# A change to a kernel

A Trainium2 kernel in raw Bass. Each change is traced through the code before it is run; then its result is given, and at the end why.

## The inputs

The reference program's inputs, by name, type and shape:

~~~text
x: float32 [32, 128, 128]
cond_1024: float32 [32, 128]
L0_cond_Wx: float32 [128, 512]
L0_cond_Wh: float32 [128, 512]
L0_cond_b: float32 [512]
L0_ffn_norm_weight: float32 [128]
L0_ffn_router_w: float32 [8, 128]
L0_ffn_sw1: float32 [128, 512]
L0_ffn_sb1: float32 [512]
L0_ffn_sw2: float32 [512, 128]
L0_ffn_sb2: float32 [128]
L0_ffn_ew1: float32 [8, 128, 512]
L0_ffn_eb1: float32 [8, 512]
L0_ffn_ew2: float32 [8, 512, 128]
L0_ffn_eb2: float32 [8, 128]
~~~

## The kernel

This version passes the check below.

~~~python
import concourse.bass as bass
from concourse import mybir
from contextlib import ExitStack
F32 = mybir.dt.float32
F32R = mybir.dt.float32r
I32 = mybir.dt.int32
BF16 = mybir.dt.bfloat16
F16 = mybir.dt.float16
ALU = mybir.AluOpType
ACT = mybir.ActivationFunctionType
AX = mybir.AxisListType
N = 32
T = 128
D = 128
HID = 512
E = 8
X = E + 1
KT = HID // 128
GATES = 4
GS = 128 // N
STEPS = 16
TOK = STEPS * N
NG = STEPS // GS
CHUNKS = T // STEPS
TILES = X * KT
LEAD = 4
LAG = 3
ZB = 3
OPEN = LAG + 1
WRING = 5
RING = 6
H_SCALE = 2.0 ** 12
WH_SCALE = 2.0 ** 14
WH_LEAST = 2.0 ** -40
EPS_RMS = 1e-8
EPS_TOP = 1e-6
ROW_B1 = 0
ROW_B2 = ROW_B1 + TILES
ROW_NW = ROW_B2 + X
ROW_RW = ROW_NW + 1
ROWS = ROW_RW + E
def wait(eng, sem, value):
    if not isinstance(value, int) or value > 0:
        eng.wait_ge(sem, value)
class Segment:
    def __init__(self, ffn, lstm, base, start=LEAD, lead=LEAD, last=False, has_final=True):
        self.ffn, self.lstm, self.base = ffn, lstm, base
        self.first, self.last, self.tail = ffn is None, last, lstm is None
        self.has_final = has_final
        self.start, self.end = start, STEPS + lead
        self.before = STEPS + start
        self.steps = range(start, self.end)
        self.stats_at, self.scale_at = (None, None) if self.tail else (STEPS, STEPS + 1)
        later = 0 if self.first else 1
        self.take_stats_at, self.take_scale_at = (None, None) if self.tail else (STEPS + later, STEPS + 1 + later)
        self.spare = []
        if self.first:
            self.spare += ["x_first", "params"]
        for l in self.steps:
            if self.transposes_x(l):
                self.spare.append("x_next")
            if l == self.stats_at:
                self.spare.append("stats")
            if l == self.scale_at:
                self.spare.append("scale")
            if l == start + 2 and has_final:
                self.spare.append("final")
            if l == start + 1 and ffn is not None:
                self.spare.append("comb")
    def tiles_at(self, l):
        if self.ffn is None or l < self.start:
            return range(0)
        n = self.end - self.start
        return range(TILES * (l - self.start) // n, TILES * (l - self.start + 1) // n)
    def first_layer(self, l):
        return [j + LAG for j in self.tiles_at(l) if OPEN <= j + LAG < TILES]
    def held_back(self, l):
        return [j for j in self.first_layer(l)[-1:] if j < TILES - 1]
    def beside(self, l):
        return self.held_back(l - 1) + ([2] if self.ffn is not None and l == self.start else [])
    def taken_on(self, l):
        opened = range(3, OPEN) if self.ffn is not None and l == self.start else []
        return [*opened, *(j for j in self.first_layer(l) if j not in self.held_back(l))]
    def weighed_at(self, l):
        return [j // KT - 1 for j in self.tiles_at(l) if j >= KT and j % KT == 0]
    def opens(self, l):
        return not self.tail and l == self.end - 1
    def has_step(self, l):
        return not self.tail and not (self.last and l >= STEPS)
    def transposes_x(self, l):
        return not self.tail and not self.last and l == STEPS - GS
    def starts_gates(self, l):
        return not self.tail and l % GS == 1 and not (self.last and l // GS + 1 >= NG)
    def primes(self, l):
        k = l // GS + 1
        if self.tail or (self.last and k >= NG) or l % GS not in (2, 3):
            return None
        return k, range(0, 2) if l % GS == 2 else range(2, GATES)
    def use(self, name):
        return self.base + self.spare.index(name)
    def step(self, l):
        return self.lstm * STEPS + l
def adaln_ffn_kernel(nc, x, cond, Wx, Wh, b, nw, rw, sw1, sb1, sw2, sb2, ew1, eb1, ew2, eb2, out):
    ctx = ExitStack()
    with ctx:
        def sb(name, shape, dt=F32):
            return ctx.enter_context(nc.sbuf_tensor(name, shape, dt))
        def ps(name):
            return ctx.enter_context(nc.psum_tensor(name, [128, 512], F32))
        def sem(name):
            return ctx.enter_context(nc.semaphore(name))
        x_chunk = sb("x_chunk", [128, GS, D])
        x_t = sb("x_t", [D, TOK])
        x_res = sb("x_res", [128, GS, D])
        out_sb = sb("out_sb", [128, GS, D])
        wx_raw, wh_raw = sb("wx_raw", [D, GATES * D]), sb("wh_raw", [D, GATES * D])
        wx, wh = sb("wx", [D, GATES * D]), sb("wh", [D, GATES * D])
        wh_parts = sb("wh_parts", [D, 2, GATES * D], F16)
        row_max, wh_max = sb("row_max", [D, 1]), sb("wh_max", [D, 1])
        wh_top = sb("wh_top", [D, 1])
        wh_top_inv = sb("wh_top_inv", [D, 1])
        unit = sb("unit", [D, 5])
        b_cols = sb("b_cols", [128, GATES])
        opener = sb("opener", [128, 512], F16)
        gates = [sb(f"gates{s}", [128, GATES + 1, N]) for s in range(2)]
        uv = sb("uv", [128, 2, N])
        tanh_c = sb("tanh_c", [128, N])
        o_scaled = sb("o_scaled", [128, N])
        hs = sb("hs", [128, (STEPS + LEAD) * N])
        h_a, h_b = sb("h_a", [128, (STEPS + LEAD) * N], F16), sb("h_b", [128, (STEPS + LEAD) * N], F16)
        rw_parts = sb("rw_parts", [128, 3, E], BF16)
        rw_rest = sb("rw_rest", [128, 2, E])
        h_sq = sb("h_sq", [128, TOK])
        params_in = sb("params_in", [ROWS, D])
        params = sb("params", [D, ROWS])
        given = sb("given", [N + GATES, D])
        h_init = sb("h_init", [128, N])
        nw_scaled = sb("nw_scaled", [128, 1])
        rw_scaled = sb("rw_scaled", [128, E])
        ident, ones = sb("ident", [128, 128]), sb("ones", [128, 1])
        before = sb("before", [128, E, E])
        minus_half = sb("minus_half", [128, NG])
        stats = sb("stats", [128, NG, 1 + 3 * E])
        raw_logits = sb("raw_logits", [128, NG, E])
        var, rms = sb("var", [128, NG]), sb("rms", [128, NG])
        logits, probs = sb("logits", [128, NG, E]), sb("probs", [128, NG, E])
        above, equal = sb("above", [128, NG, E, E]), sb("equal", [128, NG, E, E])
        rank, chosen = sb("rank", [128, NG, E]), sb("chosen", [128, NG, E])
        total, total_inv = sb("total", [128, NG]), sb("total_inv", [128, NG])
        comb = sb("comb", [128, E, NG])
        comb_rows = sb("comb_rows", [E * NG, 128])
        comb_bc = sb("comb_bc", [128, E, TOK])
        xn = sb("xn", [128, TOK])
        xn_hi, xn_lo = sb("xn_hi", [128, TOK], F32R), sb("xn_lo", [128, TOK], F32R)
        w_raw = [sb(f"w_raw{x_}", [128, 2, HID]) for x_ in range(WRING)]
        w_hi = sb("w_hi", [128, X, 2, HID], F32R)
        w_lo = sb("w_lo", [128, X, 2, HID], F32R)
        h_full = [sb(f"h_full{s}", [128, TOK]) for s in range(RING)]
        h_hi = [sb(f"h_hi{s}", [128, TOK], F32R) for s in range(RING)]
        h_lo = [sb(f"h_lo{s}", [128, TOK], F32R) for s in range(RING)]
        weighted = [sb(f"weighted{s}", [128, TOK]) for s in range(2)]
        acc = sb("acc", [128, TOK])
        summed = sb("summed", [128, TOK])
        gate_ps = [ps(f"gate_ps{s}") for s in range(2)]
        z_ps = [ps(f"z_ps{s}") for s in range(ZB)]
        eo_ps = [ps(f"eo_ps{s}") for s in range(2)]
        spare_ps = ps("spare_ps")
        s_consts = sem("consts")
        s_const_step = sem("const_step")
        s_params_in = sem("params_in_dma")
        s_wx_in, s_wh_in = sem("wx_dma"), sem("wh_dma")
        s_w = [sem(f"w_dma{x_}") for x_ in range(X)]
        s_x = sem("x_chunk_dma")
        s_given_in = sem("given_dma")
        s_res = sem("x_res_dma")
        s_out = sem("out_dma")
        s_setup_ps = sem("setup_transposed")
        s_opened = sem("gate_banks_opened")
        s_zero_c = sem("cell_zeroed")
        s_bcols = sem("b_cols_done")
        s_given = sem("h_init_done")
        s_bias = sem("bias_in_bank")
        s_params = sem("params_done")
        s_row_max = sem("row_max_done")
        s_unit = sem("unit_done")
        s_wx = sem("wx_scaled")
        s_spare = sem("spare_written")
        s_spare_read = sem("spare_read")
        s_gates = sem("gates_summed")
        s_gates_act = sem("gates_tanh")
        s_uv = sem("uv_done")
        s_c = sem("cell_done")
        s_tanh_c = sem("tanh_c_done")
        s_o = sem("o_scaled_done")
        s_ha = sem("h_a_done")
        s_hs = sem("hs_done")
        s_wh = sem("wh_split")
        s_h = sem("h_done")
        s_w_hi = sem("w_hi_done")
        s_w_split = sem("w_split_done")
        s_z = sem("z_done")
        s_hf = sem("h_full_done")
        s_hi = sem("h_hi_done")
        s_lo = sem("h_lo_done")
        s_l2 = sem("h_used")
        s_wt = sem("weighted_done")
        s_acc = sem("acc_done")
        s_sq = sem("h_sq_done")
        s_copied = sem("lead_copied")
        s_raw = sem("raw_logits_done")
        s_var = sem("var_done")
        s_rms = sem("rms_done")
        s_logits = sem("logits_done")
        s_probs = sem("probs_done")
        s_route = sem("route_step")
        s_xhi = sem("xn_hi_done")
        s_xlo = sem("xn_lo_done")
        s_comb = sem("comb_done")
        s_masked = sem("ties_masked")
        s_row = sem("comb_rows_dma")
        s_bc = [sem(f"comb_bc_dma{s}") for s in range(2)]
        ROUTE = 7
        UNITS = 9
        UNIT_WH, UNIT_WH_HALF, UNIT_WX, UNIT_WX_HALF, UNIT_TANH = range(5)
        WH_STEPS = 3
        PARAM_STEPS = 7
        block = ctx.enter_context(nc.Block())
        FIRST_LEAD = 2
        intro = Segment(None, 0, 0, start=0, lead=FIRST_LEAD, has_final=False)
        early = Segment(0, 1, len(intro.spare), start=FIRST_LEAD, has_final=False)
        loop_base = early.base + len(early.spare)
        loop_uses = len(Segment(1, 2, 0).spare)
        LOOP_END = CHUNKS - 2
        def looped(i):
            return Segment(i, i + 1, (i - 1) * loop_uses + loop_base)
        late = Segment(CHUNKS - 2, CHUNKS - 1, loop_base + (LOOP_END - 1) * loop_uses, last=True)
        outro = Segment(CHUNKS - 1, None, late.base + len(late.spare))
        FINAL_USE = outro.base + len(outro.spare)
        def run(eng, segment):
            segment(intro)
            segment(early)
            with eng.Fori(1, LOOP_END) as i:
                segment(looped(i))
            segment(late)
            segment(outro)
        comb_dram = nc.dram_tensor("comb_scratch", (CHUNKS, E * TOK), F32, kind="Internal").ap()
        def by_step(tile):
            return tile[:, :].rearrange("p (g t n) -> p g t n", g=NG, t=GS)
        def by_group(tile):
            return tile[:, :].rearrange("p (t n g) -> p g t n", t=GS, n=N)
        x_by_chunk = x.rearrange("n (c g t) d -> c n g (t d)", g=NG, t=GS)
        out_by_chunk = out.rearrange("n (c g t) d -> c n g (t d)", g=NG, t=GS)
        @block.sync
        def _(sp):
            def load_x(c):
                sp.dma_start(x_chunk[:, :, :].rearrange("p t d -> p (t d)"), x_by_chunk[c]).then_inc(s_x, 16)
            def load_residual(c):
                sp.dma_start(x_res[:, :, :].rearrange("p t d -> p (t d)"), x_by_chunk[c]).then_inc(s_res, 16)
            def store(c):
                sp.dma_start(out_by_chunk[c], out_sb[:, :, :].rearrange("p t d -> p (t d)")).then_inc(s_out, 16)
            rows = [(ROW_B1, sb1.rearrange("(j p) -> j p", p=128)), (ROW_B1 + KT, eb1.rearrange("e (j p) -> (e j) p", p=128)),
                    (ROW_B2, sb2.rearrange("(a p) -> a p", a=1)), (ROW_B2 + 1, eb2),
                    (ROW_NW, nw.rearrange("(a p) -> a p", a=1)), (ROW_RW, rw)]
            sp.dma_start(given[0:N, :], cond).then_inc(s_given_in, 16)
            sp.dma_start(given[N:, :], b.rearrange("(g p) -> g p", p=128)).then_inc(s_given_in, 16)
            load_x(0)
            for r, src in rows:
                sp.dma_start(params_in[r:r + src.shape[0], :], src).then_inc(s_params_in, 16)
            def load_expert(n):
                w1, w2 = (sw1, sw2) if n == 0 else (ew1[n - 1], ew2[n - 1])
                sp.dma_start(w_raw[n % WRING][:, 0, :], w1).then_inc(s_w[n], 16)
                sp.dma_start(w_raw[n % WRING][:, 1, :].rearrange("p (j o) -> p j o", j=KT),
                             w2.rearrange("(j p) o -> p j o", p=128)).then_inc(s_w[n], 16)
            for n in range(WRING):
                load_expert(n)
            def segment(g):
                if not g.tail and not g.last:
                    sp.wait_ge(s_spare, g.use("x_first") + 1 if g.first else g.base)
                    load_x(g.lstm + 1)
                for l in g.steps:
                    if l == g.start + 1 and g.ffn is not None:
                        sp.wait_ge(s_spare_read, g.use("comb") + 1)
                        sp.dma_start(comb_dram[g.ffn].rearrange("(r t) -> r t", t=128), comb_rows[:, :]).then_inc(s_row, 16)
                        sp.wait_ge(s_row, (g.ffn + 1) * 16)
                        for half in range(2):
                            wait(sp, s_wt, g.ffn * X - (0 if half else E // 2))
                            sp.dma_start(comb_bc[:, half * E // 2:(half + 1) * E // 2, :].rearrange("p e t -> p (e t)"),
                                         comb_dram[g.ffn, half * E // 2 * TOK:(half + 1) * E // 2 * TOK].partition_broadcast(128)
                                         ).then_inc(s_bc[half], 16)
                    if l == g.start + 2 and g.ffn is not None:
                        if g.has_final:
                            sp.wait_ge(s_spare_read, g.use("final") + 1)
                            store(g.ffn - 1)
                        load_residual(g.ffn)
                    n = WRING + l // 2 - 1
                    if g.first and l % 2 == 0 and WRING <= n < X:
                        sp.wait_ge(s_w_split, 2 * (n - WRING + 1))
                        load_expert(n)
            run(sp, segment)
            sp.wait_ge(s_spare_read, FINAL_USE + 1)
            store(CHUNKS - 1)
            sp.wait_ge(s_out, 16 * CHUNKS)
        @block.gpsimd
        def _(pool):
            count = [0]
            def ordered(ins):
                count[0] += 1
                ins.then_inc(s_const_step, 1)
                pool.wait_ge(s_const_step, count[0])
            nc.gpsimd.memset(opener[:, :], 0.0).then_inc(s_consts, 1)
            ordered(nc.gpsimd.memset(ident[:, :], 0.0))
            nc.gpsimd.affine_select(out=ident[:, :], in_=ident[:, :], compare_op=ALU.not_equal, fill=1.0, base=0,
                                    pattern=[[-1, 128]], channel_multiplier=1).then_inc(s_consts, 1)
            nc.gpsimd.memset(ones[:, :], 1.0)
            ordered(nc.gpsimd.memset(before[:, :, :], 1.0))
            ordered(nc.gpsimd.affine_select(out=before[:, :, :], in_=before[:, :, :], compare_op=ALU.is_gt,
                                            fill=0.0, base=0, pattern=[[1, E], [-1, E]], channel_multiplier=0))
            nc.gpsimd.memset(minus_half[:, :], -0.5).then_inc(s_consts, 1)
            pool.wait_ge(s_consts, 3)
            def segment(g):
                for l in g.steps:
                    if l == g.take_stats_at:
                        pool.wait_ge(s_var, g.lstm + 1)
                        nc.gpsimd.tensor_tensor(rms[:, :], var[:, :], minus_half[:, :], ALU.pow).then_inc(s_rms, 1)
                        pool.wait_ge(s_rms, g.lstm + 1)
                        pool.wait_ge(s_raw, g.lstm + 1)
                        nc.gpsimd.tensor_tensor(logits[:, :, :], raw_logits[:, :, :],
                                                rms[:, :].unsqueeze(2).broadcast_to([128, NG, E]), ALU.mult).then_inc(s_logits, 1)
                    for n in g.weighed_at(l):
                        if n > 0:
                            pool.wait_ge(s_wt, g.ffn * X + n + 1)
                            wait(pool, s_acc, g.ffn * E + n - 1)
                            nc.gpsimd.tensor_tensor(acc[:, :], acc[:, :], weighted[n % 2][:, :], ALU.add).then_inc(s_acc, 1)
                    if l == g.end - 1 and g.ffn is not None and not g.tail:
                        pool.wait_ge(s_wt, (g.ffn + 1) * X)
                        pool.wait_ge(s_acc, (g.ffn + 1) * E - 1)
                        if g.has_final:
                            pool.wait_ge(s_spare, g.use("final") + 1)
                        nc.gpsimd.tensor_tensor(by_group(summed), by_step(acc), by_step(weighted[(X - 1) % 2]), ALU.add).then_inc(s_acc, 1)
                    if l == g.take_scale_at:
                        pool.wait_ge(s_route, g.lstm * ROUTE + 2)
                        nc.gpsimd.tensor_tensor(equal[:, :, :, :], equal[:, :, :, :],
                                                before[:, :, :].unsqueeze(1).broadcast_to([128, NG, E, E]), ALU.mult).then_inc(s_masked, 1)
                        pool.wait_ge(s_masked, g.lstm * 2 + 1)
                        nc.gpsimd.tensor_tensor(above[:, :, :, :], above[:, :, :, :], equal[:, :, :, :], ALU.add).then_inc(s_masked, 1)
            run(pool, segment)
        @block.scalar
        def _(act):
            act.dma_start(wh_raw[:, :], Wh).then_inc(s_wh_in, 16)
            act.dma_start(wx_raw[:, :], Wx).then_inc(s_wx_in, 16)
            act.wait_ge(s_consts, 2)
            nc.scalar.mul(gates[0][:, GATES, :], ident[:, 0:N], 0.0).then_inc(s_zero_c, 1)
            def evacuate_x(use):
                act.wait_ge(s_spare, use + 1)
                nc.scalar.copy(by_step(x_t), by_group(spare_ps)).then_inc(s_spare_read, 1)
            def start_gates(group):
                nc.scalar.copy(gate_ps[group % 2][:, :].rearrange("p (g c) -> p g c", g=GATES),
                               b_cols[:, :].unsqueeze(2).broadcast_to([128, GATES, 128])).then_inc(s_bias, 1)
            evacuate_x(intro.use("x_first"))
            act.wait_ge(s_wx_in, 16)
            act.wait_ge(s_unit, UNITS)
            S = (GATES - 1) * D
            nc.scalar.mul(wx[:, 0:S], wx_raw[:, 0:S], unit[:, UNIT_WX_HALF:UNIT_WX_HALF + 1])
            nc.scalar.mul(wx[:, S:], wx_raw[:, S:], unit[:, UNIT_WX:UNIT_WX + 1]).then_inc(s_wx, 1)
            act.wait_ge(s_opened, 1)
            act.wait_ge(s_bcols, 1)
            start_gates(0)
            def squares(g, k):
                act.wait_ge(s_hs, g.step(GS * (k + 1)))
                if k == 0 and not g.first:
                    act.wait_ge(s_copied, g.lstm)
                cols = slice(k * 128, (k + 1) * 128)
                nc.scalar.activation(h_sq[:, cols], hs[:, cols], ACT.Square).then_inc(s_sq, 1)
            def relu(c, j):
                J = c * TILES + j
                act.wait_ge(s_z, J + 1)
                wait(act, s_l2, J - RING + 1)
                bias = params[:, ROW_B1 + j:ROW_B1 + j + 1]
                if j % 2 == 0:
                    nc.scalar.activation(h_hi[j % RING][:, :], z_ps[j % ZB][:, :], ACT.Relu, bias=bias)
                nc.scalar.activation(h_full[j % RING][:, :], z_ps[j % ZB][:, :], ACT.Relu, bias=bias).then_inc(s_hf, 1)
            def segment(g):
                for l in g.steps:
                    if g.has_step(l):
                        s = g.step(l)
                        act.wait_ge(s_gates, s + 1)
                        nc.scalar.activation(gates[l % 2][:, 0:GATES, :],
                                             gate_ps[(l // GS) % 2][:, :].rearrange("p (g t n) -> p g t n", g=GATES, n=N)[:, :, l % GS, :],
                                             ACT.Tanh, scale=unit[:, UNIT_TANH:UNIT_TANH + 1]).then_inc(s_gates_act, 1)
                    if not g.tail and (l == STEPS or (l % GS == 2 and GS < l < STEPS)):
                        squares(g, l // GS - 1)
                    if g.starts_gates(l):
                        start_gates(l // GS + 1)
                    for j in g.beside(l):
                        relu(g.ffn, j)
                    if g.opens(l) and not g.first:
                        relu(g.lstm, 0)
                    if g.has_step(l):
                        act.wait_ge(s_c, s + 1)
                        nc.scalar.activation(tanh_c[:, :], gates[(l + 1) % 2][:, GATES, :], ACT.Tanh, scale=0.5).then_inc(s_tanh_c, 1)
                    if g.first and l < 2 * X:
                        n, w = l // 2, l % 2
                        act.wait_ge(s_w[n], 32)
                        nc.scalar.copy(w_hi[:, n, w, :], w_raw[n % WRING][:, w, :]).then_inc(s_w_hi, 1)
                    if g.transposes_x(l):
                        evacuate_x(g.use("x_next"))
                    for j in g.taken_on(l):
                        relu(g.ffn, j)
                    if l == g.scale_at:
                        act.wait_ge(s_logits, g.lstm + 1)
                        nc.scalar.activation(probs[:, :, :], logits[:, :, :], ACT.Sigmoid).then_inc(s_probs, 1)
                    if g.opens(l):
                        for j in range(0 if g.first else 1, 2):
                            relu(g.lstm, j)
            run(act, segment)
        @block.vector
        def _(dve):
            def chain(sem):
                n = [0]
                def step(ins):
                    n[0] += 1
                    ins.then_inc(sem, 1)
                    dve.wait_ge(sem, n[0])
                    return n[0]
                return step
            S = (GATES - 1) * D
            dve.wait_ge(s_wh_in, 16)
            nc.vector.tensor_reduce(row_max[:, :], wh_raw[:, :], AX.X, ALU.max, apply_absolute_value=True).then_inc(s_row_max, 1)
            dve.wait_ge(s_setup_ps, 1)
            scale = chain(s_unit)
            scale(nc.vector.tensor_reduce(wh_max[:, :], eo_ps[0][:, 0:128], AX.X, ALU.max))
            scale(nc.vector.tensor_scalar(row_max[:, :], wh_max[:, :], WH_LEAST, None, ALU.max))
            scale(nc.vector.tensor_scalar(wh_top[:, :].bitcast(I32), row_max[:, :].bitcast(I32), 0x7F800000, None, ALU.bitwise_and))
            scale(nc.vector.reciprocal(wh_top_inv[:, :], wh_top[:, :]))
            for column, factor in ((UNIT_WH, WH_SCALE), (UNIT_WH_HALF, WH_SCALE / 2), (UNIT_WX, WH_SCALE * H_SCALE),
                                   (UNIT_WX_HALF, WH_SCALE * H_SCALE / 2)):
                nc.vector.tensor_scalar(unit[:, column:column + 1], wh_top_inv[:, :], factor, None, ALU.mult).then_inc(s_unit, 1)
            nc.vector.tensor_scalar(unit[:, UNIT_TANH:UNIT_TANH + 1], wh_top[:, :], 1.0 / (WH_SCALE * H_SCALE), None, ALU.mult).then_inc(s_unit, 1)
            dve.wait_ge(s_unit, UNITS)
            dve.wait_ge(s_setup_ps, 2)
            nc.vector.tensor_scalar(b_cols[:, 0:GATES - 1], eo_ps[1][:, N:N + GATES - 1], unit[:, UNIT_WX_HALF:UNIT_WX_HALF + 1], None, ALU.mult)
            nc.vector.tensor_scalar(b_cols[:, GATES - 1:], eo_ps[1][:, N + GATES - 1:N + GATES], unit[:, UNIT_WX:UNIT_WX + 1], None, ALU.mult).then_inc(s_bcols, 1)
            param_step = chain(s_params)
            wh_step = chain(s_wh)
            nc.vector.tensor_scalar(wh[:, 0:S], wh_raw[:, 0:S], unit[:, UNIT_WH_HALF:UNIT_WH_HALF + 1], None, ALU.mult)
            wh_step(nc.vector.tensor_scalar(wh[:, S:], wh_raw[:, S:], unit[:, UNIT_WH:UNIT_WH + 1], None, ALU.mult))
            nc.vector.tensor_scalar(h_init[:, :], eo_ps[1][:, 0:N], H_SCALE, None, ALU.mult).then_inc(s_given, 1)
            dve.wait_ge(s_wh, 1)
            wh_step(nc.vector.tensor_copy(wh_parts[:, 0, :], wh[:, :]))
            nc.vector.tensor_tensor(wh_parts[:, 1, :], wh[:, :], wh_parts[:, 0, :], ALU.subtract).then_inc(s_wh, 1)
            def prepare_params(l):
                if l == 1:
                    dve.wait_ge(s_spare, intro.use("params") + 1)
                    nc.vector.tensor_copy(params[:, :], spare_ps[:, 0:ROWS]).then_inc(s_spare_read, 1)
                    dve.wait_ge(s_spare_read, intro.use("params") + 1)
                    param_step(nc.vector.tensor_scalar(nw_scaled[:, :], params[:, ROW_NW:ROW_NW + 1], 1.0 / H_SCALE, None, ALU.mult))
                if l == 2:
                    param_step(nc.vector.tensor_scalar(rw_scaled[:, :], params[:, ROW_RW:ROW_RW + E], nw_scaled[:, 0:1], None, ALU.mult))
                    param_step(nc.vector.tensor_copy(rw_parts[:, 0, :], rw_scaled[:, :]))
                if l == 3:
                    param_step(nc.vector.tensor_tensor(rw_rest[:, 0, :], rw_scaled[:, :], rw_parts[:, 0, :], ALU.subtract))
                    param_step(nc.vector.tensor_copy(rw_parts[:, 1, :], rw_rest[:, 0, :]))
                if l == 4:
                    param_step(nc.vector.tensor_tensor(rw_rest[:, 1, :], rw_rest[:, 0, :], rw_parts[:, 1, :], ALU.subtract))
                    last = param_step(nc.vector.tensor_copy(rw_parts[:, 2, :], rw_rest[:, 1, :]))
                    assert last == PARAM_STEPS
            def split(c, j):
                J = c * TILES + j
                dve.wait_ge(s_hf, J + 1)
                if j % 2:
                    nc.vector.tensor_copy(h_hi[j % RING][:, :], h_full[j % RING][:, :]).then_inc(s_hi, 1)
                    dve.wait_ge(s_hi, c * (TILES // 2) + j // 2 + 1)
                nc.vector.tensor_tensor(h_lo[j % RING][:, :], h_full[j % RING][:, :],
                                        h_hi[j % RING][:, :].bitcast(F32), ALU.subtract).then_inc(s_lo, 1)
            def weigh(c, n):
                dve.wait_ge(s_l2, c * TILES + (n + 1) * KT)
                b2 = params[:, ROW_B2 + n:ROW_B2 + n + 1]
                if n == 0:
                    nc.vector.tensor_scalar(acc[:, :], eo_ps[0][:, :], b2, None, ALU.add).then_inc(s_wt, 1)
                else:
                    dve.wait_ge(s_bc[(n - 1) // (E // 2)], (c + 1) * 16)
                    wait(dve, s_acc, c * E + n - 2)
                    nc.vector.scalar_tensor_tensor(weighted[n % 2][:, :], eo_ps[n % 2][:, :], b2, comb_bc[:, n - 1, :],
                                                   ALU.add, ALU.mult).then_inc(s_wt, 1)
            def final(ffn, use):
                dve.wait_ge(s_spare, use + 1)
                dve.wait_ge(s_res, 16 * (ffn + 1))
                wait(dve, s_out, 16 * ffn)
                nc.vector.tensor_tensor(out_sb[:, :, :], spare_ps[:, :].rearrange("p (t d) -> p t d", t=GS),
                                        x_res[:, :, :], ALU.add).then_inc(s_spare_read, 1)
            def split_xn(g):
                c = g.lstm
                dve.wait_ge(s_spare_read, g.use("scale") + 1)
                wait(dve, s_z, c * TILES)
                nc.vector.tensor_copy(xn_hi[:, :], xn[:, :]).then_inc(s_xhi, 1)
                dve.wait_ge(s_xhi, c + 1)
                nc.vector.tensor_tensor(xn_lo[:, :], xn[:, :], xn_hi[:, :].bitcast(F32), ALU.subtract).then_inc(s_xlo, 1)
            def compare(c):
                dve.wait_ge(s_probs, c + 1)
                other = probs[:, :, :].unsqueeze(2).broadcast_to([128, NG, E, E])
                own = probs[:, :, :].unsqueeze(3).broadcast_to([128, NG, E, E])
                nc.vector.tensor_tensor(above[:, :, :, :], other, own, ALU.is_gt).then_inc(s_route, 1)
                nc.vector.tensor_tensor(equal[:, :, :, :], other, own, ALU.is_equal).then_inc(s_route, 1)
            def choose(c):
                n = [2]
                def ordered(ins):
                    n[0] += 1
                    ins.then_inc(s_route, 1)
                    dve.wait_ge(s_route, c * ROUTE + n[0])
                dve.wait_ge(s_masked, (c + 1) * 2)
                ordered(nc.vector.tensor_reduce(rank[:, :, :], above[:, :, :, :], AX.X, ALU.add))
                ordered(nc.vector.scalar_tensor_tensor(chosen[:, :, :], rank[:, :, :], 1.5, probs[:, :, :], ALU.is_lt, ALU.mult))
                ordered(nc.vector.tensor_reduce(total[:, :], chosen[:, :, :], AX.X, ALU.add))
                ordered(nc.vector.tensor_scalar(total_inv[:, :], total[:, :], EPS_TOP, None, ALU.add))
                ordered(nc.vector.reciprocal(total[:, :], total_inv[:, :]))
                nc.vector.tensor_tensor(comb[:, :, :].rearrange("p e g -> p g e"), chosen[:, :, :],
                                        total[:, :].unsqueeze(2).broadcast_to([128, NG, E]), ALU.mult).then_inc(s_comb, 1)
                assert n[0] == ROUTE
            def take_spare(g, l):
                if l == g.take_stats_at:
                    dve.wait_ge(s_spare, g.use("stats") + 1)
                    nc.vector.tensor_copy(stats[:, :, :], spare_ps[:, 0:NG * (1 + 3 * E)].rearrange("p (g k) -> p g k", g=NG)).then_inc(s_spare_read, 1)
                    dve.wait_ge(s_spare_read, g.use("stats") + 1)
                    nc.vector.tensor_scalar(var[:, :], stats[:, :, 0], 1.0 / (D * H_SCALE * H_SCALE), EPS_RMS, ALU.mult, ALU.add).then_inc(s_var, 1)
                    nc.vector.tensor_reduce(raw_logits[:, :, :], stats[:, :, 1:].rearrange("p g (k e) -> p g e k", k=3),
                                            AX.X, ALU.add).then_inc(s_raw, 1)
                if l == g.take_scale_at:
                    dve.wait_ge(s_spare, g.use("scale") + 1)
                    nc.vector.scalar_tensor_tensor(xn[:, :], hs[:, 0:TOK], nw_scaled[:, 0:1], spare_ps[:, :], ALU.mult, ALU.mult).then_inc(s_spare_read, 1)
            def segment(g):
                for l in g.steps:
                    if not g.first:
                        take_spare(g, l)
                    if g.has_step(l):
                        s, now, nxt = g.step(l), gates[l % 2], gates[(l + 1) % 2]
                        dve.wait_ge(s_gates_act, s + 1)
                        if g.first and l == 0:
                            dve.wait_ge(s_zero_c, 1)
                        wait(dve, s_c, s)
                        nc.vector.scalar_tensor_tensor(uv[:, :, :], now[:, 0:2, :], 1.0, now[:, 3:5, :], ALU.add, ALU.mult).then_inc(s_uv, 1)
                        dve.wait_ge(s_uv, s + 1)
                        nc.vector.scalar_tensor_tensor(nxt[:, GATES, :], uv[:, 1, :], 0.5, uv[:, 0, :], ALU.mult, ALU.add).then_inc(s_c, 1)
                        nc.vector.tensor_scalar(o_scaled[:, :], now[:, 2, :], 1.0, H_SCALE / 2, ALU.add, ALU.mult).then_inc(s_o, 1)
                    for j in g.beside(l):
                        split(g.ffn, j)
                    if l == g.end - 1 and g.ffn is not None:
                        weigh(g.ffn, X - 1)
                    if g.opens(l) and not g.first:
                        split(g.lstm, 0)
                    if g.has_step(l):
                        dve.wait_ge(s_tanh_c, s + 1)
                        dve.wait_ge(s_o, s + 1)
                        cols = slice(l * N, (l + 1) * N)
                        nc.vector.tensor_tensor(h_a[:, cols], o_scaled[:, :], tanh_c[:, :], ALU.mult).then_inc(s_ha, 1)
                        nc.vector.tensor_tensor(hs[:, cols], o_scaled[:, :], tanh_c[:, :], ALU.mult).then_inc(s_hs, 1)
                        dve.wait_ge(s_hs, s + 1)
                        nc.vector.tensor_tensor(h_b[:, cols], hs[:, cols], h_a[:, cols], ALU.subtract).then_inc(s_h, 1)
                    if g.first:
                        take_spare(g, l)
                    if l == g.start + 2 and g.has_final:
                        final(g.ffn - 1, g.use("final"))
                    if g.first:
                        prepare_params(l)
                    if g.first and l < 2 * X:
                        n, w = l // 2, l % 2
                        dve.wait_ge(s_w_hi, l + 1)
                        nc.vector.tensor_tensor(w_lo[:, n, w, :], w_raw[n % WRING][:, w, :], w_hi[:, n, w, :].bitcast(F32), ALU.subtract).then_inc(s_w_split, 1)
                    if l == g.start + 1 and g.ffn is not None:
                        dve.wait_ge(s_spare, g.use("comb") + 1)
                        nc.vector.tensor_copy(comb_rows[:, :], spare_ps[0:E * NG, 0:128]).then_inc(s_spare_read, 1)
                    for j in g.taken_on(l):
                        split(g.ffn, j)
                    if l == g.take_scale_at:
                        split_xn(g)
                        compare(g.lstm)
                    if l == g.start and not g.first and not g.tail:
                        dve.wait_ge(s_h, g.step(l))
                        for state in (h_a, h_b, hs):
                            last = nc.vector.tensor_copy(state[:, 0:g.start * N], state[:, TOK:TOK + g.start * N])
                        last.then_inc(s_copied, 1)
                    if l == g.start and g.ffn is not None:
                        choose(g.ffn)
                    for n in g.weighed_at(l):
                        weigh(g.ffn, n)
                    if g.opens(l):
                        for j in range(0 if g.first else 1, 2):
                            split(g.lstm, j)
            run(dve, segment)
            dve.wait_ge(s_acc, CHUNKS * E - 1)
            dve.wait_ge(s_wt, CHUNKS * X)
            nc.vector.tensor_tensor(by_group(summed), by_step(acc), by_step(weighted[(X - 1) % 2]), ALU.add).then_inc(s_acc, 1)
            final(CHUNKS - 1, FINAL_USE)
        @block.tensor
        def _(pe):
            def to_spare(g_use):
                wait(pe, s_spare_read, g_use)
            def transpose_x(c, use):
                pe.wait_ge(s_x, 16 * (c + 1))
                to_spare(use)
                for t in range(GS):
                    last = nc.tensor.transpose(spare_ps[:, t * 128:(t + 1) * 128], x_chunk[:, t, :], ident[:, :])
                last.then_inc(s_spare, 1)
            def prime(group, which):
                bank = gate_ps[group % 2]
                for k in which:
                    nc.tensor.matmul(bank[:, k * 128:(k + 1) * 128], wx[:, k * D:(k + 1) * D],
                                     x_t[:, (group % NG) * 128:(group % NG + 1) * 128], start=False, stop=False,
                                     skip_group_check=True)
            def lstm_step(g, l):
                s = g.step(l)
                bank = gate_ps[(l // GS) % 2]
                if g.first and l == 0:
                    pe.wait_ge(s_wh, 1)
                    pe.wait_ge(s_given, 1)
                    for k in range(GATES):
                        c0 = k * 128
                        last = nc.tensor.matmul(bank[:, c0:c0 + N], wh[:, k * D:(k + 1) * D], h_init[:, :], start=False, stop=False,
                                                skip_group_check=True)
                    last.then_inc(s_gates, 1)
                    return
                if g.first and l == 1:
                    pe.wait_ge(s_wh, WH_STEPS)
                prev = l - 1 if l > g.start else g.before - 1
                cols = slice(prev * N, (prev + 1) * N)
                wait(pe, s_ha, s)
                for h, parts in ((h_a, (0, 1)), (h_b, (0,))):
                    for k in range(GATES):
                        c0 = k * 128 + (l % GS) * N
                        for w in parts:
                            if h is h_b and k == 0 and w == 0:
                                wait(pe, s_h, s)
                            last = nc.tensor.matmul(bank[:, c0:c0 + N], wh_parts[:, w, k * D:(k + 1) * D], h[:, cols], start=False,
                                                    stop=(l % GS == GS - 1), skip_group_check=True)
                last.then_inc(s_gates, 1)
            def layer1(c, j):
                J = c * TILES + j
                n, k = j // KT, j % KT
                if j == 0:
                    pe.wait_ge(s_xlo, c + 1)
                wait(pe, s_hf, J - ZB + 1)
                if isinstance(c, int) and c == 0 and k == 0:
                    pe.wait_ge(s_w_split, 2 * n + 1)
                z, cols = z_ps[j % ZB][:, :], slice(k * 128, (k + 1) * 128)
                nc.tensor.matmul(z, w_hi[:, n, 0, cols], xn_hi[:, :], start=True, stop=False)
                nc.tensor.matmul(z, w_lo[:, n, 0, cols], xn_hi[:, :], start=False, stop=False)
                nc.tensor.matmul(z, w_hi[:, n, 0, cols], xn_lo[:, :], start=False, stop=True).then_inc(s_z, 1)
            def layer2(g, j):
                J = g.ffn * TILES + j
                n, k = j // KT, j % KT
                pe.wait_ge(s_lo, J + 1)
                if k == 0:
                    wait(pe, s_wt, g.ffn * X + (n - 1 if n else 0))
                if isinstance(g.ffn, int) and g.ffn == 0 and k == 0:
                    pe.wait_ge(s_w_split, 2 * n + 2)
                eo, cols = eo_ps[n % 2][:, :], slice(k * 128, (k + 1) * 128)
                nc.tensor.matmul(eo, w_hi[:, n, 1, cols], h_hi[j % RING][:, :], start=(k == 0), stop=False)
                nc.tensor.matmul(eo, w_lo[:, n, 1, cols], h_hi[j % RING][:, :], start=False, stop=False)
                nc.tensor.matmul(eo, w_hi[:, n, 1, cols], h_lo[j % RING][:, :], start=False, stop=(k == KT - 1)).then_inc(s_l2, 1)
            def broadcast_columns(src):
                for k in range(NG):
                    last = nc.tensor.transpose(spare_ps[:, k * 128:(k + 1) * 128], src(k).broadcast_to([128, 128]), ident[:, :])
                last.then_inc(s_spare, 1)
            def final(ffn, use):
                pe.wait_ge(s_acc, E * (ffn + 1))
                to_spare(use)
                for k in range(GS):
                    last = nc.tensor.transpose(spare_ps[:, k * 128:(k + 1) * 128], summed[:, k * 128:(k + 1) * 128], ident[:, :])
                last.then_inc(s_spare, 1)
            def segment(g):
                if g.first:
                    pe.wait_ge(s_consts, 1)
                    for bank in gate_ps:
                        last = nc.tensor.matmul(bank[:, :], opener[:, 0:128], opener[:, :], start=True, stop=True)
                    last.then_inc(s_opened, 1)
                    pe.wait_ge(s_consts, 2)
                    pe.wait_ge(s_row_max, 1)
                    nc.tensor.transpose(eo_ps[0][:, 0:128], row_max[:, 0:1].broadcast_to([128, 128]), ident[:, :]).then_inc(s_setup_ps, 1)
                    pe.wait_ge(s_given_in, 32)
                    nc.tensor.transpose(eo_ps[1][:, 0:N + GATES], given[:, :], ident[0:N + GATES, 0:N + GATES]).then_inc(s_setup_ps, 1)
                    transpose_x(0, g.use("x_first"))
                    pe.wait_ge(s_wx, 1)
                    pe.wait_ge(s_bias, 1)
                    wait(pe, s_spare_read, g.use("x_first") + 1)
                    prime(0, range(GATES))
                for l in g.steps:
                    if g.has_step(l):
                        lstm_step(g, l)
                    if g.first and l == 0:
                        pe.wait_ge(s_params_in, 6 * 16)
                        to_spare(g.use("params"))
                        nc.tensor.transpose(spare_ps[:, 0:ROWS], params_in[:, :], ident[0:ROWS, 0:ROWS]).then_inc(s_spare, 1)
                    if g.transposes_x(l):
                        transpose_x(g.lstm + 1, g.use("x_next"))
                    if g.primes(l):
                        if l == STEPS - GS + 2:
                            wait(pe, s_spare_read, g.use("x_next") + 1)
                        if l % GS == 2:
                            pe.wait_ge(s_bias, g.lstm * NG + l // GS + 2)
                        prime(*g.primes(l))
                    if l == g.start + 2 and g.has_final:
                        final(g.ffn - 1, g.use("final"))
                    for j in g.tiles_at(l):
                        if OPEN <= j + LAG < TILES:
                            layer1(g.ffn, j + LAG)
                        layer2(g, j)
                    if l == g.start + 1 and g.ffn is not None:
                        pe.wait_ge(s_comb, g.ffn + 1)
                        to_spare(g.use("comb"))
                        nc.tensor.transpose(spare_ps[0:E * NG, 0:128], comb[:, :, :].rearrange("p e g -> p (e g)"), ident[:, :]).then_inc(s_spare, 1)
                    if l == g.stats_at:
                        pe.wait_ge(s_sq, NG * (g.lstm + 1))
                        if g.first:
                            pe.wait_ge(s_consts, 3)
                            pe.wait_ge(s_params, PARAM_STEPS)
                        to_spare(g.use("stats"))
                        for q in range(NG):
                            cols, c0 = slice(q * 128, (q + 1) * 128), q * (1 + 3 * E)
                            nc.tensor.matmul(spare_ps[:, c0:c0 + 1], h_sq[:, cols], ones[:, :], start=True, stop=True)
                            parts = rw_parts[:, :, :].rearrange("p k e -> p (k e)")
                            nc.tensor.matmul(spare_ps[:, c0 + 1:c0 + 1 + 3 * E], h_a[:, cols], parts, start=True, stop=False)
                            last = nc.tensor.matmul(spare_ps[:, c0 + 1:c0 + 1 + 3 * E], h_b[:, cols], parts, start=False, stop=True)
                        last.then_inc(s_spare, 1)
                    if l == g.scale_at:
                        pe.wait_ge(s_rms, g.lstm + 1)
                        to_spare(g.use("scale"))
                        broadcast_columns(lambda k: rms[:, k:k + 1])
                    if g.opens(l):
                        for j in range(OPEN):
                            layer1(g.lstm, j)
            run(pe, segment)
            final(CHUNKS - 1, FINAL_USE)
_INS = ['x', 'cond_1024', 'L0_cond_Wx', 'L0_cond_Wh', 'L0_cond_b', 'L0_ffn_norm_weight', 'L0_ffn_router_w', 'L0_ffn_sw1',
        'L0_ffn_sb1', 'L0_ffn_sw2', 'L0_ffn_sb2', 'L0_ffn_ew1', 'L0_ffn_eb1', 'L0_ffn_ew2', 'L0_ffn_eb2']
_OUTS = [((N, T, D), 'float32')]
def kernel(**inputs):
    import numpy as _np
    import concourse.bacc as _bacc
    from concourse import mybir as _mybir
    from concourse.bass_utils import run_bass_kernel_spmd as _run
    nc = _bacc.Bacc("TRN2", target_bir_lowering=False, num_devices=1)
    arrays, args = {}, []
    for name in _INS:
        a = _np.ascontiguousarray(inputs[name])
        arrays[f"in_{name}_dram"] = a
        args.append(nc.dram_tensor(f"in_{name}_dram", a.shape, _mybir.dt.from_np(a.dtype), kind="ExternalInput").ap())
    for i, (shape, dtype) in enumerate(_OUTS):
        dt = _mybir.dt.from_np(_np.dtype(dtype))
        args.append(nc.dram_tensor(f"out_{i}_dram", shape, dt, kind="ExternalOutput").ap())
    adaln_ffn_kernel(nc, *args)
    r = _run(nc, [arrays], core_ids=[0])
    return r.results[0]["out_0_dram"]
~~~

## The check

Each version is built for the chip and then run in the instruction-level simulator with its race detector on. The run must end, and the outputs must be finite and agree with the reference within bounds. A version can fail by a data race, a semaphore race, a deadlock, NaN or inf, wrong values, a read of memory that it has not written, or a refusal by the build. The simulator fills memory that was never written with NaN and refuses most reads of bytes that still belong to an earlier tile.

## Change 1, to the kernel above

~~~diff
--- before.py
+++ after.py
@@ -70,8 +70,9 @@
     def tiles_at(self, l):
         if self.ffn is None or l < self.start:
             return range(0)
-        n = self.end - self.start
-        return range(TILES * (l - self.start) // n, TILES * (l - self.start + 1) // n)
+        work = [j + sum(OPEN <= k + LAG < TILES for k in range(j)) for j in range(TILES)]
+        per_step = 2 * TILES / (self.end - self.start)
+        return [j for j in range(TILES) if int(work[j] / per_step) == l - self.start]
     def first_layer(self, l):
         return [j + LAG for j in self.tiles_at(l) if OPEN <= j + LAG < TILES]
     def held_back(self, l):
@@ -476,6 +477,7 @@
                 dve.wait_ge(s_l2, c * TILES + (n + 1) * KT)
                 b2 = params[:, ROW_B2 + n:ROW_B2 + n + 1]
                 if n == 0:
+                    wait(dve, s_acc, c * E)
                     nc.vector.tensor_scalar(acc[:, :], eo_ps[0][:, :], b2, None, ALU.add).then_inc(s_wt, 1)
                 else:
                     dve.wait_ge(s_bc[(n - 1) // (E // 2)], (c + 1) * 16)
~~~

### Trace

1. The diff, hunk by hunk.
 - `tiles_at`: distributes the 36 layer-2 tiles over steps by a work count instead of evenly. It feeds `first_layer`, `held_back`, `beside`, `taken_on` and `weighed_at`, so it touches z_ps, eo_ps, the h rings, acc, s_z, s_hf, s_lo, s_l2, s_wt and s_acc.
 - `weigh`, n == 0: adds `wait(dve, s_acc, c * E)` before acc is written.

2. Table. `OPEN <= k + LAG < TILES` holds for k = 1..32, so work is 0, 1, 3, 5, then 2j-1 up to 65 at j=33, then 66, 67. Start 4, end 20: per_step is 4.5. Offset 0 has tiles 0,1,2; 1 has 3,4; 2 has 5,6,7 (9/4.5 is exactly 2); 6 has 14,15,16; 12 has 28,29; 13 has 30,31; 14 has 32..35; 15 has none. `early` (2 to 20): per_step is 4; offset 0 has 0,1,2; 1 has 3,4; 15 has 31,32; 16 has 33,34,35; 17 none. Each tile appears once, in order.

3. Does an empty last step lose a relu or split? At offset 14 `first_layer` is [35], and `j < TILES - 1` keeps 35 from being held back. `beside` there is [34], `taken_on` is [35]. In `early`, offset 15 takes 34 and 35 and holds neither. Offset 0 gives `first_layer` [4,5], held [5], taken [3,4]; offset 1 has beside [5], taken [6]. The sequence stays 0..35, so counts on s_hf, s_hi and s_lo match. Closed.

4. Can PE, ACT and DVE lock at the first offset? PE issues layer2(0), layer1(4), layer2(1), layer1(5), layer2(2). layer1(4) needs relu 1 and layer2(1) needs split 1, both queued by the previous segment's `opens`. layer1(5) needs relu 2 and layer2(2) needs split 2, both from `beside`. relu(2) waits only for a z tile from the preceding `opens` and for old s_l2. At offset 1, layer1(6) and (7) need relu 3 and 4, taken at offset 0. No cycle.

5. Middle and late trips. With three tiles a..a+2, the last layer1 needs relu(a+2) and the last layer2 needs split(a+2), which `beside` supplies. At l=18 layer1(35) needs relu 32, held at 16 and taken at 17; layer2(35) needs split 35, which precedes `split_xn` on DVE. `wait(dve, s_z, c * TILES)` in `split_xn` is then met by layer1(35), so xn_hi is not overwritten under a matmul. Closed.

6. Ring reuse: relu(j) still waits s_l2 for layer2(j-6), and layer1(j) waits s_hf for relu(j-3), before writing a z bank. These follow tile numbers, not steps. Each z tile owns a PSUM bank, so the Trainium skill's bank-collision rule is satisfied by the same waits.

7. acc. Tile 4 now falls at start+1, so weigh(0) precedes DVE's `final` wait at start+2, which formerly implied the old summed was finished. Can weigh(0) overwrite acc while GpSimd reads it for `summed`? Per chunk s_acc gains seven adds (n=1..7) plus summed: 8 = E. For c=1 the wait is 8, for c=7 it is 56: exactly after the previous summed. c=0 skips, with no earlier reader. Only GpSimd raises s_acc during these waits, so no substitute increment can meet it. Closed by the new wait.

8. Can that wait deadlock? The previous summed waits for s_wt c*X, raised by weigh(8) at the previous l=19, for seven adds, and for s_spare of the previous segment's `final`. All were queued before this segment. PE's `final` at start+2 needs that summed and, through `to_spare`, DVE's comb copy of start+1, which precedes weigh(0) on DVE. weigh(0)'s s_l2 wait needs layer2(3), issued in start+1. No cycle.

9. eo_ps and weighted. layer2 n=2 (j=8, offset 3) waits for s_wt c*X+1, after weigh(0). n=0 and n=1 wait for the whole previous chunk. weigh(2) waits s_acc c*E before reusing weighted[0], the buffer summed reads. weigh(8) at l=19 waits s_l2 36, already queued at 18. Closed.

10. comb: `choose` at start, transpose and DMA at start+1, first use in weigh(1) at offset 3, guarded by s_bc. The transpose follows layer2(4), whose split 4 was taken at start, so DVE's comb copy is not circular. Spare uses keep their order.

11. At l=19 `opens` follows no tiles: layer1(0) waits s_xlo from l=18 and relu 33. GpSimd's add 7 at l=18 needs weigh(7), after `compare`; its masking follows. No cycle.

12. Weighing: no fault found. The riskiest new access is weigh(0)'s earlier write of acc, closed by `wait(dve, s_acc, c * E)`. The forecast is a pass; what risk remains is a cross-engine wait cycle.

Verdict before the run: it passes the check (chance of passing: 93 in 100).

### Result

The version passed the check.

## Why change 1 passed

A near version failed with a data race:

~~~text
RaceCondition: Single-core race (core 0)
WRITE(acc) without proper synchronization with prior op READ(acc) which is Pool instruction #28, but this WRITE is only synchronized with Pool instructions through #27.
Prior Instruction I-230 :  PL TensorTensor wait:S[acc_done]>=7 out=[dt.float32@summed_set:[[512, 128], [1, 4], [4, 128]]] in=[dt.float32@acc_set:[[512, 128], [1, 512]], dt.float32@weighted0_set:[[512, 128], [1, 512]]] op=AluOpType.add  update:S[acc_done]++1
[cut]
~~~

From that version to this one:

~~~diff
--- before.py
+++ after.py
@@ -71,5 +71,5 @@
         if self.ffn is None or l < self.start:
             return range(0)
-        work = [j + min(j, TILES - OPEN) - min(1, j) * (OPEN - LAG - 1) for j in range(TILES)]
+        work = [j + sum(OPEN <= k + LAG < TILES for k in range(j)) for j in range(TILES)]
         per_step = 2 * TILES / (self.end - self.start)
         return [j for j in range(TILES) if int(work[j] / per_step) == l - self.start]
@@ -478,4 +478,5 @@
                 b2 = params[:, ROW_B2 + n:ROW_B2 + n + 1]
                 if n == 0:
+                    wait(dve, s_acc, c * E)
                     nc.vector.tensor_scalar(acc[:, :], eo_ps[0][:, :], b2, None, ALU.add).then_inc(s_wt, 1)
                 else:
~~~

The most exposed place is `weigh` with n == 0. Tile 4 has work 7 and `per_step` is 4.5 in the looped segments, so weigh(0) now runs at start+1. The passing kernel put tile 4 at start+2, after DVE's `final` call. That call waits for `s_spare`, hence for PE's `pe.wait_ge(s_acc, E * (ffn + 1))`, so the previous `summed` had already read acc.

At start+1 this protection comes too late, and `wait(dve, s_acc, c * E)` replaces it. Each chunk gives seven adds plus `summed`, which is 8 = E, so the wait is met only when the previous `summed` is complete.

The near version lacks that line. Its message names a Pool read of acc with `wait:S[acc_done]>=7` writing `summed_set`: chunk 0's `summed`, Pool #28. The unsynchronized write is likely chunk 1's weigh(0). Being ordered only through #27 fits DVE's `dve.wait_ge(s_masked, (c + 1) * 2)` in `choose`, which likely covers the masking add issued just before `summed`.

The deciding rule comes from the message and the code: a write to acc must be ordered after the Pool instruction that still reads it.

On a chip. No chip run of this version is shown, and a pass in the simulator leaves that open.

The trace in hindsight. The forecast was right. Step 7 decided it: it found that weigh(0) moved ahead of DVE's `final`, counted 7 + 1 = 8 increments, and closed the hazard with the new wait. The near version's message shows the same hazard when the line is absent. The pass settles, for the simulator, the cycle doubts of steps 4, 8, 10 and 11 and the empty last offset of step 3.

To carry over. When a schedule change moves a buffer's first write earlier, check which wait formerly placed it after the other engine's last read, and count whether a new wait's value includes that reader's increment.
